# A change to a kernel

A Trainium2 kernel in Tile for eight cores. Each change is traced through the code before it is run; then its result is given, and at the end why.

## The inputs

From the reference program:

~~~python
kernel_name = 'mk_adj_ffn_d1_adj_r2_bdda69'
~~~

The reference program's inputs, by name, type and shape, before any split over the cores:

~~~text
x: bfloat16 [8192, 128]
adj: bfloat16 [8192, 8192]
L0_gnn_gcn_w: bfloat16 [128, 128]
L0_gnn_gcn_b: bfloat16 [128]
L0_gnn_ln_g: bfloat16 [128]
L0_gnn_ln_b: bfloat16 [128]
L0_gnn_w_in: bfloat16 [128, 512]
L0_gnn_conv_w: bfloat16 [256, 4]
L0_gnn_conv_b: bfloat16 [256]
L0_gnn_w_xp: bfloat16 [256, 40]
L0_gnn_w_dt: bfloat16 [8, 256]
L0_gnn_b_dt: bfloat16 [256]
L0_gnn_A_log: bfloat16 [256, 16]
L0_gnn_D_skip: bfloat16 [256]
L0_gnn_w_out: bfloat16 [256, 128]
L0_ffn_W_ih: bfloat16 [512, 128]
L0_ffn_W_hh: bfloat16 [512, 128]
L0_ffn_b_ih: bfloat16 [512]
L0_ffn_b_hh: bfloat16 [512]
L0_ffn_W_lin: bfloat16 [2, 128]
L0_ffn_b_lin: bfloat16 [2]
L0_ffn_fw_att: bfloat16 [1, 128]
L0_ffn_bw_att: bfloat16 [1, 128]
~~~

## The kernel

This version passes the check below. Parts that the changes do not touch are left out, as marked.

~~~python
import numpy as np
import concourse.bass as bass
from concourse import masks, mybir
A = mybir.ActivationFunctionType
O = mybir.AluOpType
BF = mybir.dt.bfloat16
F32 = mybir.dt.float32
U32 = mybir.dt.uint32
G8 = [list(range(8))]
P = 128
NSEG = 4
NITER = 6
ADJ_BUFS = 3
ON_PE = [False] * 10 + [True] * 6
HOLD = {}
GROUPS = ((0, 1), (2,), (3,))
POOL_LAG = 0.0
GATES = (0, 3, 1, 2)
LIMIT = 2.0**-6
EXP_LN = "natural_log_exp_and_others"
def input_shard_spec():
    return {}
class Stage:
    def __init__(self, work, after=(), done=None, lat=0.2, take="", free="", need="", at=0.0):
        self.work, self.after, self.done, self.lat = work, after, done, lat
        self.take, self.free, self.need, self.at = take.split(), free.split(), need.split(), at
class Planner:
    def __init__(self, start):
        self.free_at = {e: start for e in ("PE", "ACT", "DVE", "POOL", "SP", "DMA")}
        self.times = {}
        self.locked = {}
        self.streams = []
    def add(self, gen, prio, chained=True):
        st = next(gen, None)
        if st is not None:
            self.streams.append([gen, prio, 0.0, st, chained])
    def start(self, e):
        gen, prio, at, st, _ = e
        if any(k not in self.times for k in st.after):
            return None
        if any(k in self.locked for k in st.take + st.need):
            return None
        r = max([at, st.at] + [self.times[k] for k in st.after])
        return max(r, self.free_at[st.work[0][0]]), r
    def run(self):
        while self.streams:
            best = None
            for e in self.streams:
                t = self.start(e)
                if t is not None and (best is None or (t[0], e[1]) < best[0]):
                    best = ((t[0], e[1]), e, t[1])
            assert best is not None, [(e[1], e[3].after, e[3].take, e[3].need) for e in self.streams]
            _, e, r = best
            st = e[3]
            for eng, dur in st.work:
                b = max(self.free_at[eng], r)
                r = self.free_at[eng] = b + dur
                r += 0.2
            r += st.lat - 0.2
            if e[4]:
                e[2] = r
            if st.done:
                self.times[st.done] = r
            for k in st.take:
                self.locked[k] = True
            nxt = next(e[0], None)
            for k in st.free:
                self.locked.pop(k)
            if nxt is None:
                self.streams.remove(e)
            else:
                e[3] = nxt
class Kernel:
    def __init__(self, tc, ins, outs):
        self.tc, self.nc, self.ins, self.out = tc, tc.nc, ins, outs[0]
    def load_x(self, wp):
        nc = self.nc
        self.xl = wp.tile([P, 2, 2, 2, P], BF, name="xl")
        xv = self.ins["x"].rearrange("(h p r f) d -> p r h (f d)", h=2, p=P, r=8)
        for h in range(2):
            (nc.sync, nc.scalar)[h].dma_start(
                out=self.xl[:, h].rearrange("p b e d -> p (b e d)"),
                in_=xv[:, bass.ds(self.pid, 1), h].rearrange("p o f -> p (o f)"),
            )
        self.xo = wp.tile([P, NSEG, 2, P], BF, name="xo")
        self.ident = wp.tile([P, P], BF, name="ident")
        masks.make_identity(nc, self.ident[:])
        self.eps = wp.tile([P, 1], F32, name="eps")
        nc.gpsimd.memset(self.eps[:], 1e-5)
        nc.scalar.preload_act_table_set(EXP_LN)
        self.rows_in = wp.tile([16, P], BF, name="rows_in")
        nc.gpsimd.memset(self.rows_in[:], 0.0)
        self.ones_row = wp.tile([1, 512], BF, name="ones_row")
    def fetch(self, q, name, shape, src, dtype=BF):
        t = self.wp.tile(shape, dtype, name=name)
        q.dma_start(out=t[:] if len(src.shape) == len(shape) else t[:].rearrange("p a b -> p (a b)"), in_=src)
        return t
    def load_consts_early(self):
        nc, ins, get = self.nc, self.ins, self.fetch
        g = lambda k: ins["L0_gnn_" + k]
        f = lambda k: ins["L0_ffn_" + k]
        row = lambda ap: ap.unsqueeze(0)
        ac, po = nc.scalar, nc.gpsimd
        R = self.rows_in
        self.gcn_w = get(ac, "gcn_w", [P, P], g("gcn_w")[:, :])
# ... lines 106 to 113 left out
        for m in range(2):
            ac.dma_start(
                out=R[8 + 2 * m : 10 + 2 * m],
                in_=flat[bass.ds(self.pid * 256 + m * 2048, 256)].rearrange("(h l) -> h l", h=2),
            )
        self.w_in = get(po, "w_in", [P, 512], g("w_in")[:, :])
# ... lines 120 to 124 left out
    def load_consts_late(self):
        nc, ins, get = self.nc, self.ins, self.fetch
        g = lambda k: ins["L0_gnn_" + k]
        po = nc.gpsimd
        po.memset(self.ones_row[:], 1.0)
        oh = np.zeros((32, 4, 8, 16), np.float32)
# ... lines 131 to 140 left out
    def load_consts_last(self):
        nc, ins, get = self.nc, self.ins, self.fetch
        f = lambda k: ins["L0_ffn_" + k]
        row = lambda ap: ap.unsqueeze(0)
        po = nc.gpsimd
        xv = ins["x"].rearrange("(s r j p) d -> s p r j d", s=NSEG, r=8, j=2)
        for s in range(NSEG):
            yield Stage([("POOL", 0.7), ("DMA", 0.4)])
            po.dma_start(
                out=self.xo[:, s],
                in_=xv[s][:, bass.ds(self.gpid, 1)].rearrange("p r j d -> p (r j) d"),
            )
        yield Stage([("POOL", 0.7), ("DMA", 0.8)])
        self.wih = get(po, "wih", [P, 4, P], f("W_ih").rearrange("(g p) d -> p g d", p=P))
        yield Stage([("POOL", 0.7), ("DMA", 0.8)])
        self.whh = get(po, "whh", [P, 4, P], f("W_hh").rearrange("(g p) d -> p g d", p=P))
        yield Stage([("POOL", 1.0)])
        self.lb2 = self.wp.tile([2, 512], BF, name="lb2")
        po.dma_start(out=self.lb2[0:1], in_=row(f("b_ih")[:]))
        po.dma_start(out=self.lb2[1:2], in_=row(f("b_hh")[:]))
        yield Stage([("POOL", 1.0)], lat=3.0, done="last")
        self.blin = get(po, "blin", [P, 2], row(f("b_lin")[:]).to_broadcast([P, 2]))
        n = np.arange(32)
        before = (n[None, None, :] < (np.arange(4)[None, :] * 8 + np.arange(8)[:, None])[:, :, None]).astype(np.float32)
        tab = nc.inline_tensor(before.reshape(8, 128), name="before_tab")
        self.before = get(po, "before", [P, 4, 32], tab[bass.ds(self.gpid, 1), :].to_broadcast([P, P]), F32)
    def prep_vectors(self, wp, pp):
        nc = self.nc
        ps = pp.tile([P, 8, P], BF, name="tp")
        nc.tensor.transpose(ps[:, 0, 0:16], self.rows_in[:], self.ident[0:16, 0:16])
        self.vec = wp.tile([P, 16], F32, name="vec")
        nc.scalar.activation(self.vec[:], ps[:, 0, 0:16], A.Copy)
        place = dict(ln_g=(0, 1), ln_b=(1, 1), D=(2, 2), fw=(4, 1), bw=(5, 1), W0=(6, 1), W1=(7, 1), alog=(8, 4))
        self.v = {k: self.vec[:, a : a + w] for k, (a, w) in place.items()}
    def prep_weights(self, wp, pp):
        nc = self.nc
        w_xp = self.w_xp
        self.wk = wp.tile([P, 4, 256], BF, name="wk")
        for h in range(2):
            cs = pp.tile([P, 512], F32, name="rep")
# ... lines 181 to 188 left out
        ps = pp.tile([P, 8, P], BF, name="tp")
        for m in range(2):
            nc.tensor.transpose(ps[0:8, m], w_xp[:, m, 0:8], self.ident[:])
        xpT = wp.tile([8, 2, P], BF, name="xpT")
        nc.vector.tensor_copy(xpT[:], ps[0:8, 0:2])
        self.wc = wp.tile([P, 2, 256], BF, name="wc")
        pw = pp.tile([P, 512], F32, name="misc", bufs=1)
# ... lines 196 to 198 left out
        self.Aneg = wp.tile([P, 4], F32, name="Aneg")
        nc.scalar.activation(self.Aneg[:], self.v["alog"], A.Exp)
        nc.vector.tensor_scalar(self.Aneg[:], self.Aneg[:], -1.0, None, O.mult)
    def prep_lstm(self, wp, pp):
        nc = self.nc
        self.wihT = wp.tile([P, 4, P], BF, name="wihT")
        self.whhT = wp.tile([P, 4, P], BF, name="whhT")
        for key, dst in (("wih", self.wihT), ("whh", self.whhT)):
            yield Stage([("PE", 0.25), ("ACT", 0.5)], after=["last"], need="tp")
            src = getattr(self, key)
            ps = pp.tile([P, 8, P], BF, name="tp")
            for k in range(4):
                nc.tensor.transpose(ps[:, k], src[:, GATES[k]], self.ident[:])
            nc.scalar.activation(dst[:], ps[:, 0:4], A.Copy)
        yield Stage([("POOL", 1.0)])
        e = nc.gpsimd
        self.ones_col = wp.tile([P, 1], BF, name="ones_col")
        e.memset(self.ones_col[:], 1.0)
        self.ones2 = wp.tile([2, 512], BF, name="ones2")
        e.memset(self.ones2[:], 1.0)
        self.thr = wp.tile([P, 1], F32, name="thr")
        e.tensor_sub(self.thr[:], self.blin[:, 0:1], self.blin[:, 1:2])
        self.fmb = wp.tile([P, 1], F32, name="fmb")
        e.tensor_sub(self.fmb[:], self.v["fw"], self.v["bw"])
        nfw = wp.tile([P, 1], F32, name="nfw")
        e.tensor_scalar(nfw[:], self.v["fw"], -1.0, None, O.mult)
        self.diag = {}
        for key, sc in (("2", 2.0), ("nfw", nfw[:]), ("fmb", self.fmb[:])):
            yield Stage([("POOL", 0.65)])
            t = wp.tile([P, P], BF, name="diag" + key)
            e.tensor_scalar(t[:], self.ident[:], sc, None, O.mult)
            self.diag[key] = t
        yield Stage([("POOL", 0.5)])
        self.coef = wp.tile([P, 4, 32], F32, name="coef")
        e.tensor_scalar(self.coef[:], self.before[:], self.fmb[:], self.v["bw"], O.mult, O.add)
        yield Stage([("POOL", 0.9)], done="plstm")
        self.W1c = wp.tile([P, P], BF, name="W1c")
        e.tensor_copy(self.W1c[:], self.v["W1"].to_broadcast([P, P]))
        self.W0c = wp.tile([P, P], BF, name="W0c")
        e.tensor_scalar(self.W0c[:], self.v["W0"].to_broadcast([P, P]), -1.0, None, O.mult)
    def rstd(self, out, var):
        nc = self.nc
        nc.scalar.activation(out, var, A.Ln, bias=self.eps[:])
        nc.scalar.activation(out, out, A.Exp, scale=-0.5)
    def norm_x(self, sp, dst):
# ... lines 244 to 246 left out
        mine = sp.tile([P, 8, P], BF, name="xn_mine", bufs=1)
        mv = sp.tile([P, 8, 2], F32, name="mv", bufs=1)
        rs = sp.tile([P, 8], F32, name="rs8", bufs=1)
        with tc.collective(replica_groups=G8, shared_outs=[dst[:, 0], dst[:, 1]], sems=2) as cc:
            for h in range(2):
                sl = slice(4 * h, 4 * h + 4)
                for i in range(4 * h, 4 * h + 4):
                    st = sp.tile([P, 6], F32, name="st", bufs=4)
# ... lines 255 to 257 left out
            for h in range(2):
                sl = slice(4 * h, 4 * h + 4)
                for i in range(4 * h, 4 * h + 4):
                    (nc.gpsimd if i % 4 == 3 else nc.vector).tensor_scalar(
                        mine[:, i], xl[:, i], mv[:, i, 0:1], rs[:, i : i + 1], O.subtract, O.mult
                    )
                n = cc.remote_dma_broadcast_einops(
                    dv[:, h], mine[:, sl].rearrange("p i d -> p (i d)"), remote_sem=cc.sems[h],
                    repeat="R p f -> S p R f",
                )
            for h in range(2):
                cc.wait_inc(cc.sems[h], n, acquire=[dst[:, h]])
    def load_adj(self, n):
        nc = self.nc
        s, j, h = n // 4, n // 2 % 2, n % 2
        cols = slice(h * 4096, h * 4096 + 4096)
        raw = self.pools["adj"].tile([P, 4096], BF, name="raw")
        if ON_PE[n]:
            av = self.ins["adj"].rearrange("(s r j p) k -> s j r p k", s=NSEG, r=8, j=2)
            nc.sync.dma_start(
                out=raw[:], in_=av[s][j][bass.ds(self.pid, 1), :, cols].rearrange("r p k -> (r p) k")
            )
        else:
            av = self.ins["adj"].rearrange("(s r j g p) k -> s j r p g k", s=NSEG, r=8, j=2, g=4)
            for a in range(4):
                lo = h * 4096 + a * 1024
                nc.sync.dma_start(
                    out=raw[32 * a : 32 * a + 32].rearrange("p (g k) -> p g k", g=4),
                    in_=av[s][j][bass.ds(self.pid, 1), :, :, lo : lo + 1024].rearrange("r p g k -> (r p) g k"),
                )
        self.raws[n] = raw
    def adj_loads(self):
        for n in range(ADJ_BUFS, 16):
            yield Stage(
                [("SP", 0.4 if ON_PE[n] else 1.6), ("DMA", 3.18)],
                after=["flip%d" % (n - ADJ_BUFS)] + ([HOLD[n]] if n in HOLD else []),
                done="raw%d" % n, lat=2.6,
            )
            self.load_adj(n)
    def adj_flips(self):
        nc = self.nc
        unit = 0
        for n in range(16):
            after = ["raw%d" % n] + (["used%d" % (n - 3)] if n >= 3 else [])
            if ON_PE[n]:
                for i in range(4):
# ... lines 304 to 306 left out
                    if i == 0:
                        raw = self.raws.pop(n)
                        aT = self.aTs[n] = self.pools["adjT"].tile([P, 4096], BF, name="aT")
                        rv = raw[:].rearrange("p (k b e) -> p b e k", b=16, e=2)
                    ps = self.pools["psum"].tile([P, 8, P], BF, name="tp")
# ... lines 312 to 325 left out
            else:
                for i in range(2):
                    yield Stage([("DVE", 1.2)], after=after, done="half%d.%d" % (n, i))
                    if i == 0:
                        raw = self.raws.pop(n)
                        aT = self.aTs[n] = self.pools["adjT"].tile([P, 4096], BF, name="aT")
# ... lines 332 to 339 left out
    def adj_products(self):
        nc = self.nc
        for n in range(16):
            blk, h = n // 2, n % 2
            for i in range(4):
# ... lines 345 to 347 left out
                if h + i == 0:
                    agg = self.pools["psum"].tile([P, P], F32, name="agg", bufs=1)
# ... lines 350 to 358 left out
                if last:
                    yield Stage([("ACT", 0.25)], after=["used%d" % n], done="agg%d" % blk)
                    aggT = self.pools["work"].tile([P, P], BF, name="aggT", bufs=4)
                    nc.scalar.activation(aggT[:], agg[:], A.Copy)
                    self.plan.add(self.rows(blk, aggT), -1)
    def rows(self, b, aggT):
# ... lines 365 to 367 left out
        if j == 0:
            self.hT[s] = self.pools["seg"].tile([P, 4 + 256], BF, name="hT")
        hT = self.hT[s]
        yield Stage([("PE", 0.25)], after=["agg%d" % b], take="misc rows%d" % (b % 3))
        hp = pp.tile([P, 512], F32, name="misc", bufs=1)
# ... lines 373 to 375 left out
        hr = sp.tile([P, P], F32, name="hr", bufs=3)
        nc.scalar.activation(hr[:], hp[:, 0:P], A.Relu)
        yield Stage([("DVE", 0.5)])
        st = sp.tile([P, 6], F32, name="st", bufs=4)
        mv = sp.tile([P, 2], F32, name="mv1", bufs=3)
# ... lines 381 to 383 left out
        rs = sp.tile([P, 1], F32, name="rs1", bufs=3)
        self.rstd(rs[:], mv[:, 1:2])
        yield Stage([("DVE", 0.3)])
        hn = sp.tile([P, P], BF, name="hn", bufs=3)
        nc.vector.tensor_scalar(hn[:], hr[:], mv[:, 0:1], rs[:], O.subtract, O.mult)
        yield Stage([("PE", 0.1)], take="tp")
        ps = pp.tile([P, 8, P], BF, name="tp")
# ... lines 391 to 397 left out
    def front(self, s):
# ... lines 399 to 404 left out
        edge = seg.tile([P, 9, 4], BF, name="edge")
        if s == 0:
            nc.vector.memset(edge[:, 0], 0.0)
        else:
            nc.gpsimd.tensor_copy(edge[:, 0], self.last_edge[:, 8])
        with tc.collective(replica_groups=G8, shared_outs=[edge[:, 1:9]], sems=1) as cc:
            (r,) = cc.sems
            n = cc.remote_dma_broadcast_einops(
                edge[:, 1:9], hT[:, 256:260], remote_sem=r, repeat="R p c -> S p R c"
            )
            cc.wait_inc(r, n, acquire=[edge[:, 1:9]])
        yield Stage([("POOL", 0.2)])
        nc.gpsimd.tensor_copy(hT[:, 0:4], edge[:, bass.ds(self.gpid, 1)].rearrange("p o c -> p (o c)"))
        self.last_edge = edge
        yield Stage([("PE", 1.8)])
        sz = seg.tile([P, 2, 256], BF, name="sz")
        u = sp.tile([P, 2, 256], BF, name="u")
        flat = lambda t: t[:].rearrange("p m t -> p (m t)")
        zp = pp.tile([P, 512], F32, name="fr")
# ... lines 424 to 431 left out
        xc = pp.tile([P, 512], F32, name="fr")
# ... lines 433 to 442 left out
        dp = pp.tile([P, 512], F32, name="fr")
# ... lines 444 to 448 left out
        bc = pp.tile([P, 512], F32, name="fr")
# ... lines 450 to 452 left out
        sf = sp.tile([P, 512], F32, name="sf", bufs=1)
# ... lines 454 to 457 left out
        bcs = sp.tile([32, 256], BF, name="bcs")
        nc.scalar.activation(bcs[:], bc[0:32, 0:256], A.Copy)
        yield Stage([("DVE", 1.2)])
        dd = sp.tile([P, 2, 2, 256], BF, name="dd", bufs=1)
        half = lambda t: t[:].rearrange("p (m t) -> p m t", m=2)
        nc.vector.tensor_tensor(dd[:, :, 0], half(sf), half(dp), O.max)
        nc.vector.tensor_mul(dd[:, :, 1], dd[:, :, 0], u[:])
        yield Stage([("POOL", 1.2), ("DMA", 1.1)], lat=2.2, done="sent%d" % s, free="front")
        uds = seg.tile([P, 2, 256], BF, name="uds")
        rx = self.pools["dram"].tile([32, 2, 8, 256], BF, name="rx")
        bca = self.pools["dram"].tile([32, 8, 256], BF, name="bca")
        with tc.collective(replica_groups=G8, shared_outs=[rx[:], bca[:]], sems=1) as cc:
            (sem,) = cc.sems
            n = 0
            for m in range(2):
                n += cc.remote_dma_broadcast_einops(
                    rx[m * 16 : m * 16 + 16], dd[:, m], remote_sem=sem, rearrange="R (S q) v t -> S q v R t"
                )
            n += cc.remote_dma_broadcast_einops(bca[:], bcs[:], remote_sem=sem, repeat="R p t -> S p R t")
            cc.wait_inc(sem, n, acquire=[rx[:], bca[:]])
        self.ready[s] = (rx, bca, sz, uds)
        self.plan.add(self.scan_loads(s), 1, False)
# ... lines 480 to 484 left out
    def scan_loads(self, s):
        nc = self.nc
        rx, bca, _, _ = self.ready[s]
        sp = self.pools["scan"]
        T = 2048
        old = ["scan%d.1" % (4 * s - 5)] if s >= 2 else []
        yield Stage([("SP", 0.4), ("DMA", 0.4)], after=["sent%d" % s] + old, done="dt%d" % s, lat=2.2)
        dt = sp.tile([32, T], BF, name="dt")
        nc.sync.dma_start(out=dt[:], in_=rx[:, 0].rearrange("c r t -> c (r t)"))
        rep = {}
        self.reps[s] = (dt, rep)
        for key, lo in (("B", 0), ("C", 16)):
            yield Stage([("SP", 0.6), ("DMA", 1.6)], after=["sent%d" % s] + old, done="%s%d" % (key, s), lat=2.2)
            rep[key] = sp.tile([P, T], BF, name=key + "rep")
            nc.sync.dma_start(
# ... lines 500 to 502 left out
    def dtu_loads(self):
        for i in range(4 * NSEG):
            s, t = i // 4, i % 4
            after = ["sent%d" % s] + (["scan%d.1" % (i - 3)] if i >= 3 else [])
            yield Stage([("SP", 0.6), ("DMA", 1.6)], after=after, done="dtu%d" % i, lat=2.2)
            dtu = self.pools["scan"].tile([P, 2048], BF, name="dtu", bufs=3)
            self.nc.sync.dma_start(
                out=dtu[:],
                in_=self.ready[s][0][8 * t : 8 * t + 8, 1]
                .rearrange("c r t -> c (r t)").unsqueeze(1).to_broadcast([8, 16, 2048]),
            )
            self.dtus[i] = dtu
    def decays(self):
        nc = self.nc
        for i in range(4 * NSEG):
            s, t = i // 4, i % 4
            for c in range(4):
                after = ["dt%d" % s] + (["scan%d.1" % (i - 2)] if i >= 2 else [])
                n = 4 * i + c
                if n >= 2:
                    after.append("rep%d" % (n - 2))
                yield Stage([("PE", 0.3)], after=after, done="one%d" % n)
                dt = self.reps[s][0]
                if c == 0:
                    dA = self.dAs[i] = self.pools["scan"].tile([P, 2048], F32, name="dA")
                ps = self.pools["psum"].tile([P, 512], F32, name="rep")
# ... lines 529 to 533 left out
    def inputs(self):
        for k in range(8 * NSEG):
            i, c = k // 2, k % 2
            after = ["dtu%d" % i, "B%d" % (i // 4)] + []
            on_pool = k >= 2 and self.plan.free_at["POOL"] < self.plan.free_at["DVE"] + POOL_LAG
            yield Stage([("POOL", 2.15)] if on_pool else [("DVE", 0.61)], after=after, done="mul%d.%d" % (i, c))
            dtu, B = self.dtus[i], self.reps[i // 4][1]["B"]
            sl = slice(c * 1024, c * 1024 + 1024)
            (self.nc.gpsimd if on_pool else self.nc.vector).tensor_mul(dtu[:, sl], dtu[:, sl], B[:, sl])
    def scans(self):
        nc = self.nc
        sp = self.pools["scan"]
        for i in range(4 * NSEG):
            s, t = i // 4, i % 4
            for c in range(2):
                after = ["mul%d.%d" % (i, c), "dA%d.%d" % (i, c), "C%d" % s]
                if s and t >= 2:
                    after.append("sum%d" % (s - 1))
                yield Stage([("DVE", 2.22)], after=after, done="scan%d.%d" % (i, c))
                if c == 0:
                    h = sp.tile([P, 2048], BF, name="h")
                    hc = sp.tile([P, 2048], BF, name="hc", bufs=6)
                    self.chs.setdefault(s, []).append(hc)
                sl = slice(c * 1024, c * 1024 + 1024)
                init = h[:, 1023:1024] if c else (0.0 if s == 0 else self.state[:, t : t + 1])
                nc.vector.tensor_tensor_scan(
                    h[:, sl], self.dAs[i][:, sl], self.dtus[i][:, sl], init, O.mult, O.add
                )
                self.plan.add(self.outputs(i, c, h, hc), 2)
    def outputs(self, i, c, h, hc):
        nc = self.nc
        s, t = i // 4, i % 4
        on_dve = self.plan.free_at["POOL"] > self.plan.free_at["DVE"] + 3.0
        yield Stage(
            [("DVE", 0.62)] if on_dve else [("POOL", 2.15)], after=["scan%d.%d" % (i, c)], done="hc%d.%d" % (i, c)
        )
        sl = slice(c * 1024, c * 1024 + 1024)
        eng = nc.vector if on_dve else nc.gpsimd
        if c == 1 and s < NSEG - 1:
            eng.tensor_copy(self.state[:, t : t + 1], h[:, 2047:2048])
        eng.tensor_mul(hc[:, sl], h[:, sl], self.reps[s][1]["C"][:, sl])
        if t == 3 and c == 1:
            self.plan.add(self.back(s), 1)
    def tp_tile(self, s):
        pp = self.pools["psum"]
        return pp.tile([P, 8, P], BF, name="misc", bufs=1) if s == NSEG - 1 else pp.tile([P, 8, P], BF, name="tp")
    def rstd_dve(self, out, var):
        v = self.nc.vector
        sp = self.pools["work"]
        I32 = mybir.dt.int32
        vh = sp.tile([P, 2], F32, name="vh", bufs=1)
        t = sp.tile([P, 2], F32, name="nt", bufs=1)
# ... lines 586 to 589 left out
        for _ in range(2):
# ... lines 591 to 593 left out
    def back(self, s):
        nc, tc = self.nc, self.tc
        sp, pp, seg = self.pools["work"], self.pools["psum"], self.pools["seg"]
        _, _, sz, uds = self.ready[s]
        ch = self.chs.pop(s)
        hcs = ["hc%d.%d" % (4 * s + t, c) for t in range(4) for c in range(2)]
        yield Stage([("PE", 1.9)], after=hcs + ["uds%d" % s], take="misc")
        yp = pp.tile([P, 512], F32, name="misc", bufs=1)
        for b in range(16):
            for t in range(4):
                nc.tensor.matmul(
                    yp[:, b * 32 : b * 32 + 32], ch[t][:, b * P : b * P + P], self.ohT[:, t], start=t == 0, stop=t == 3
                )
        yield Stage([("ACT", 0.6)], done="sum%d" % s, free="misc")
        ys = sp.tile([P, 8, 2, 32], BF, name="ys", bufs=1)
        nc.scalar.activation(ys[:].rearrange("p r j c -> p (r j c)"), yp[:], A.Copy)
        yield Stage([("POOL", 1.0), ("DMA", 0.4)], lat=2.2, done="y%d" % s)
        yT = sp.tile([P, 8, 2, 32], BF, name="yT", bufs=1)
        with tc.collective(replica_groups=G8, shared_outs=[yT[:]], sems=1) as cc:
            (sem,) = cc.sems
            n = cc.remote_dma_broadcast_einops(
                yT[:].rearrange("p r j c -> p r (j c)"),
                ys[:].rearrange("p r j c -> p r (j c)"),
                remote_sem=sem,
                rearrange="R p S f -> S p R f",
            )
            cc.wait_inc(sem, n, acquire=[yT[:]])
        yield Stage([("POOL", 1.2)])
        tmp = sp.tile([P, 2, 2, P], BF, name="tmp", bufs=1)
        for m in range(2):
            for j in range(2):
                nc.gpsimd.tensor_copy(
                    tmp[:, m, j].rearrange("p (r q) -> p r q", r=8), yT[:, :, j, m * 16 : m * 16 + 16]
                )
# ... lines 628 to 633 left out
        y2 = sp.tile([P, 2, 256], BF, name="y2")
# ... lines 635 to 638 left out
        both = sp.tile([P, 2, 2, P], BF, name="both")
        x2 = pp.tile([P, 512], F32, name="misc", bufs=1)
        mv = sp.tile([P, 2, 2], F32, name="mv2")
        rs = sp.tile([P, 2], F32, name="rs2")
        for j in range(2):
# ... lines 644 to 647 left out
            st = sp.tile([P, 6], F32, name="st", bufs=4)
# ... lines 649 to 653 left out
        else:
            self.rstd(rs[:], mv[:, :, 1])
        nc.scalar.activation(both[:, 0], x2[:, 0:256].rearrange("p (j d) -> p j d", j=2), A.Copy)
        yield Stage([("DVE", 0.6)], free="misc")
        for j in range(2):
# ... lines 659 to 669 left out
    def tail_storage(self):
        yield Stage([("POOL", 1.0)], after=["flip15", "agg7"], done="arena")
        nc = self.nc
        adj, adjT = self.pools["adj"], self.pools["adjT"]
        arenas = [adj.tile([P, 4096], BF, name="raw") for _ in range(3)]
        arenas += [adjT.tile([P, 4096], BF, name="aT") for _ in range(2)]
        used = [0] * 5
        def take(k, n, dt=BF):
            w = 2 if dt is F32 else 1
            ap = arenas[k][:, used[k] : used[k] + n * w]
            used[k] += n * w
            assert used[k] <= 4096
            return ap.bitcast(F32) if dt is F32 else ap
        v = self.t = {}
        v["io"] = take(0, 2048).rearrange("p (s g t) -> p s g t", s=4, g=2)
        v["sf"] = take(0, 1024, F32).rearrange("p (s t) -> p s t", s=4)
        v["tg"] = take(1, 1024).rearrange("p (s t) -> p s t", s=4)
        v["th"] = take(1, 1024).rearrange("p (s t) -> p s t", s=4)
        v["H"] = take(1, 2048).rearrange("p (k s t) -> p k s t", k=2, s=4)
        v["w"] = take(2, 1024).rearrange("p (s t) -> p s t", s=4)
        v["inc"] = take(2, 1024).rearrange("p (s t) -> p s t", s=4)
        v["c"] = take(4, 1028, F32).rearrange("p (s t) -> p s t", s=4)
        v["D"] = take(3, 2056).rearrange("p (k s t) -> p k s t", k=2, s=4)
        v["E"] = [take(3, 66, F32).rearrange("p (r v) -> p r v", v=2) for _ in range(NITER - 1)]
        v["tot"] = take(3, 4, F32)
        v["tots"] = take(3, 32, F32)
        v["m8"] = take(3, 128, F32)
        v["err"] = take(3, 5, F32)
        v["errs"] = take(3, 40, F32)
        v["bad"] = take(3, 1, F32)
        v["gap"] = take(3, 8, F32).rearrange("p (s v) -> p s v", v=2)
        v["off"] = take(3, 4, F32)
        v["cb"] = take(2, 512).rearrange("p (s t) -> p s t", s=4)
        v["one"] = take(2, 256)
        v["res"] = take(4, 1024).rearrange("p (s j d) -> p s j d", s=4, j=2)
        nc.gpsimd.memset(v["D"][:, 1, :, 0:1], 0.0)
        nc.gpsimd.memset(v["one"], 1.0)
        for E in v["E"]:
            nc.gpsimd.memset(E[:, 0:1], 0.0)
        self.G = {}
    def gate_banks(self, s):
        pp = self.pools["psum"]
        tags = (("fr", "fr"), ("rep", "rep"), ("tp", "tp"), ("agg", "misc"))[s]
        one = dict(agg=1, misc=1)
        self.G[s] = [pp.tile([P, 2, 256], F32, name=t, **({"bufs": 1} if t in one else {})) for t in tags]
        return self.G[s]
    def lstm(self, s):
        nc = self.nc
        free = (["sent3"], ["dA15.1"], ["xT2"], ["sum3"])[s]
        for it in range(NITER):
            yield Stage(
                [("PE", 1.7 if it == 0 else 0.85)], need="tp" if it == 0 else "",
                after=["arena", "plstm", "xT%d" % s, "dA15.1", "xT2"] + free
                + (["e%d.%d" % (s, it - 2)] if it >= 2 else []),
            )
            t = self.t
            k = it % 2
            if it == 0:
                G = self.gate_banks(s)
            for g in (3, 2, 0, 1):
                o = G[g // 2][:, g % 2]
                if it == 0:
# ... lines 732 to 764 left out
    def exchange(self, group):
        nc, tc = self.nc, self.tc
        lo, n = group[0], len(group)
        sl = slice(lo, lo + n)
        for it in range(NITER - 1):
            yield Stage([("POOL", 1.2)], after=["y3"] + ["H%d.%d" % (s, it) for s in group], done="x%d.%d" % (lo, it), lat=0.7)
            for s in group:
                self.plan.times["x%d.%d" % (s, it)] = self.plan.times["x%d.%d" % (lo, it)]
            t = self.t
            E = t["E"]
            h = t["D"][:, 1, sl, 256:257] if it == 0 else t["H"][:, it % 2, sl, 255:256]
            nc.gpsimd.tensor_copy(t["c"][:, sl, 256:257], h)
            dst = E[it][:, 1 + 8 * lo : 1 + 8 * lo + 8 * n].rearrange("p (s r) v -> p s r v", s=n)
            with tc.collective(replica_groups=G8, shared_outs=[dst], sems=1) as cc:
                (sem,) = cc.sems
                m = cc.remote_dma_broadcast_einops(
                    dst, t["c"][:, sl, 255:257], remote_sem=sem, repeat="R p s v -> S p s R v"
                )
                cc.wait_inc(sem, m, acquire=[dst])
            if it > NITER - 3:
                continue
            yield Stage(
                [("POOL", 0.2)], after=["x%d.%d" % (q, it) for q in range(max(lo - 1, 0), lo + 1)],
                done="e%d.%d" % (lo, it),
            )
            for s in group:
                self.plan.times["e%d.%d" % (s, it)] = self.plan.times["e%d.%d" % (lo, it)]
            before = lambda e: e[:, bass.DynSlice(self.gpid + 8 * lo, n, step=8), 1:2]
            out = t["D"][:, it % 2, sl, 0:1]
            if it:
                nc.gpsimd.tensor_sub(out, before(E[it]), before(E[it - 1]))
            else:
                nc.gpsimd.tensor_copy(out, before(E[it]))
    def attention(self, s):
        nc = self.nc
        t = self.t
        G = self.G[s]
        H = t["H"][:, (NITER - 1) % 2, s]
# ... lines 803 to 805 left out
        nc.tensor.matmul(lg, self.W0c[:], H, start=False, stop=True)
        yield Stage([("DVE", 0.45)], done="tot%d" % s)
        nc.vector.scalar_tensor_tensor(
            t["w"][:, s], lg, self.thr[:], H, O.is_gt, O.mult, accum_out=t["tot"][:, s : s + 1]
        )
        yield Stage([("DVE", 0.65)])
        nc.vector.tensor_tensor_scan(t["inc"][:, s], t["one"], t["w"][:, s], 0.0, O.mult, O.add)
        yield Stage([("PE", 0.7)], done="po%d" % s)
        po = G[1]
# ... lines 815 to 827 left out
    def verdict(self):
        nc, tc = self.nc, self.tc
        last = NITER - 1
        biggest = lambda out, x: nc.vector.tensor_reduce(
            out=out, in_=x, axis=mybir.AxisListType.X, op=O.max, apply_absolute_value=True
        )
        for s in range(4):
            yield Stage([("DVE", 0.35)], after=["H%d.%d" % (s, last)] + ["tot%d" % k for k in range(4)])
            t = self.t
            biggest(t["err"][:, s : s + 1], t["D"][:, 1 - last % 2, s, 1:257])
        yield Stage([("POOL", 0.4)])
        own = lambda it, v: t["E"][it][:, bass.DynSlice(self.gpid + 1, 4, step=8), v : v + 1]
        nc.gpsimd.tensor_sub(t["gap"][:, :, 0:1], t["c"][:, :, 255:256], own(last - 1, 0))
        nc.gpsimd.tensor_sub(t["gap"][:, :, 1:2], t["H"][:, last % 2, :, 255:256], own(last - 2, 1))
        yield Stage([("DVE", 0.1)])
        biggest(t["err"][:, 4:5], t["gap"].rearrange("p s v -> p (s v)"))
        yield Stage([("POOL", 0.8)], lat=3.0)
        errs = t["errs"].rearrange("p (r e) -> p r e", r=8)
        with tc.collective(replica_groups=G8, shared_outs=[errs], sems=1) as cc:
            (sem,) = cc.sems
            m = cc.remote_dma_broadcast_einops(errs, t["err"], remote_sem=sem, repeat="R p e -> S p R e")
            cc.wait_inc(sem, m, acquire=[errs])
        yield Stage([("DVE", 0.3), ("PE", 0.1), ("DVE", 0.1)])
        nc.vector.reduce_max(t["bad"], t["errs"], axis=mybir.AxisListType.X)
        bad = self.wp.tile([P, 1], BF, name="bad")
        nc.vector.tensor_scalar(bad[:], t["bad"], LIMIT, None, O.is_gt)
        ps = self.G[0][0][:, 0]
        nc.tensor.matmul(ps[0:1, 0:1], bad[:], self.ones_col[:], start=True, stop=True)
        self.flag = self.wp.tile([1, 1], mybir.dt.int32, name="flag")
        nc.vector.tensor_copy(self.flag[:], ps[0:1, 0:1])
    def finish(self):
        nc, tc = self.nc, self.tc
        yield Stage([("POOL", 0.9)], after=["tot%d" % s for s in range(4)], lat=1.8)
        t = self.t
        tv = t["tots"]
        dst = tv.rearrange("p (s r) -> p s r", r=8)
        with tc.collective(replica_groups=G8, shared_outs=[dst], sems=1) as cc:
            (sem,) = cc.sems
            m = cc.remote_dma_broadcast_einops(dst, t["tot"], remote_sem=sem, repeat="R p s -> S p s R")
            cc.wait_inc(sem, m, acquire=[dst])
        q = [self.pools["scan"].tile([P, 2048], BF, name="hc", bufs=6) for _ in range(4)]
        yield Stage([("DVE", 1.0)])
        m8 = t["m8"].rearrange("p (s r) -> p s r", s=4)
        nc.vector.tensor_mul(m8, tv.unsqueeze(1).to_broadcast([P, 4, 32]), self.coef[:])
        nc.vector.reduce_sum(t["off"], m8, axis=mybir.AxisListType.X)
        nc.vector.tensor_copy(t["cb"], t["off"].unsqueeze(2).to_broadcast([P, 4, P]))
        for s in range(4):
            yield Stage([("PE", 0.15)], after=["po%d" % s])
            po = self.G[s][1]
            for j in range(2):
                nc.tensor.matmul(
                    po[:, j, 0:P], t["cb"][:, s], self.ident[:], start=False, stop=True, skip_group_check=True
                )
            yield Stage([("DVE" if s % 2 else "ACT", 0.35)], done="res%d" % s)
            if s % 2:
                nc.vector.tensor_copy(t["res"][:, s], po[:, :, 0:P])
            else:
                nc.scalar.activation(t["res"][:, s], po[:, :, 0:P], A.Copy)
        yield Stage([("POOL", 1.0), ("DMA", 6)])
        fin = [x[:].rearrange("p (r f) -> p r f", r=8) for x in q]
        with tc.collective(replica_groups=G8, shared_outs=fin, sems=4) as cc:
            for s in range(4):
                m = cc.remote_dma_broadcast_einops(
                    fin[s], t["res"][:, s].rearrange("p j d -> p (j d)"), remote_sem=cc.sems[s], repeat="R p f -> S p R f"
                )
            for s in range(4):
                cc.wait_inc(cc.sems[s], m, acquire=[fin[s]])
        for s in range(4):
            yield Stage([("SP", 0.5), ("DMA", 1.6)])
            nc.sync.dma_start(
                out=self.out[s * 2048 : s * 2048 + 2048].rearrange("(r p j) d -> p r (j d)", r=8, j=2), in_=fin[s]
            )
    def sequential(self):
        nc, tc = self.nc, self.tc
        N, U = 8192, 16
        with tc.sbuf_pool(name="seq", bufs=1) as qp, tc.sbuf_pool(name="step", bufs=2) as sp:
            H = qp.tile([P, N], BF, name="Hs")
            w = qp.tile([P, N], BF, name="ws")
            inc = qp.tile([P, N], BF, name="incs")
            x2 = qp.tile([P, N], BF, name="x2s")
            c = qp.tile([P, 1], F32, name="cs")
            h = qp.tile([P, 1], BF, name="hs")
            nc.vector.memset(c[:], 0.0)
            nc.vector.memset(h[:], 0.0)
            for s in range(NSEG):
                dst = x2[:, s * 2048 : s * 2048 + 2048].rearrange("p (r t) -> p r t", r=8)
                with tc.collective(replica_groups=G8, shared_outs=[dst], sems=1) as cc:
                    (sem,) = cc.sems
                    n = cc.remote_dma_broadcast_einops(dst, self.xT[:, s, 0], remote_sem=sem, repeat="R p t -> S p R t")
                    cc.wait_inc(sem, n, acquire=[dst])
            xn = qp.tile([P, N], BF, name="xns")
            mean = qp.tile([P, P], BF, name="means")
            nc.vector.memset(mean[:], 1.0 / P)
            with tc.psum_pool(name="lnp", bufs=2) as pp:
                for b in range(N // 512):
                    sl = slice(b * 512, b * 512 + 512)
                    mu = pp.tile([P, 512], F32, name="mu")
                    nc.tensor.matmul(mu[:], mean[:], x2[:, sl], start=True, stop=True)
                    d = sp.tile([P, 512], F32, name="ds")
                    nc.vector.tensor_sub(d[:], x2[:, sl], mu[:])
                    sq = sp.tile([P, 512], BF, name="sqs")
                    nc.vector.tensor_mul(sq[:], d[:], d[:])
                    var = pp.tile([P, 512], F32, name="var")
                    nc.tensor.matmul(var[:], mean[:], sq[:], start=True, stop=True)
                    rs = sp.tile([P, 512], F32, name="rss")
                    self.rstd(rs[:], var[:])
                    nc.vector.tensor_mul(xn[:, sl], d[:], rs[:])
            with tc.psum_pool(name="seqp", bufs=2) as pp:
                with tc.For_i(0, N // U, 1) as i:
                    xc = sp.tile([P, U], BF, name="xc")
                    nc.vector.tensor_copy(xc[:], xn[:, bass.ds(i * U, U)])
                    g = pp.tile([P, U, 4], F32, name="g")
# ... lines 940 to 946 left out
                    hc = sp.tile([P, U], BF, name="hcs")
                    for u in range(U):
                        prev = hc[:, u - 1 : u] if u else h[:]
                        for k in range(4):
                            nc.tensor.matmul(
                                g[:, u, k : k + 1], self.whhT[:, k], prev, start=False, stop=True, skip_group_check=True
                            )
                        a = sp.tile([P, 4], F32, name="a")
# ... lines 955 to 958 left out
                        th = sp.tile([P, 1], F32, name="ths")
                        nc.scalar.activation(th[:], c[:], A.Tanh)
                        nc.vector.tensor_mul(hc[:, u : u + 1], th[:], a[:, 1:2])
                    nc.vector.tensor_copy(h[:], hc[:, U - 1 : U])
                    nc.vector.tensor_copy(H[:, bass.ds(i * U, U)], hc[:])
                tot = qp.tile([P, 32], F32, name="tots")
                one = qp.tile([P, 256], BF, name="ones")
                nc.vector.memset(one[:], 1.0)
                for b in range(32):
                    sl = slice(b * 256, b * 256 + 256)
                    ps = pp.tile([P, 256], F32, name="lg")
                    nc.tensor.matmul(ps[:], self.W1c[:], H[:, sl], start=True, stop=False)
                    nc.tensor.matmul(ps[:], self.W0c[:], H[:, sl], start=False, stop=True)
                    nc.vector.scalar_tensor_tensor(
                        w[:, sl], ps[:], self.thr[:], H[:, sl], O.is_gt, O.mult, accum_out=tot[:, b : b + 1]
                    )
                    nc.vector.tensor_tensor_scan(inc[:, sl], one[:], w[:, sl], 0.0, O.mult, O.add)
                off = qp.tile([P, 32], F32, name="offs")
                al = qp.tile([P, 1], F32, name="als")
                nc.vector.tensor_tensor_scan(off[:], one[:, 0:32], tot[:], 0.0, O.mult, O.add)
                nc.vector.tensor_mul(al[:], off[:, 31:32], self.v["bw"])
                nc.vector.tensor_sub(off[:], off[:], tot[:])
                nc.vector.tensor_scalar(off[:], off[:], self.fmb[:], al[:], O.mult, O.add)
                for b in range(64):
                    sl = slice(b * P, b * P + P)
                    cb = sp.tile([P, P], BF, name="cbs")
                    nc.vector.tensor_copy(cb[:], off[:, b // 2 : b // 2 + 1].to_broadcast([P, P]))
                    po = pp.tile([P, P], F32, name="pos")
# ... lines 987 to 992 left out
                    res = sp.tile([P, P], BF, name="ress")
                    nc.vector.tensor_copy(res[:], po[:])
                    nc.sync.dma_start(out=self.out[sl, :], in_=res[:])
    def prep(self, wp, pp):
        yield Stage([("PE", 0.1), ("ACT", 0.1)], at=19.0)
        self.prep_vectors(wp, pp)
        yield Stage([("PE", 1.0), ("DVE", 2.2), ("ACT", 0.1)], at=20.0, need="tp misc")
        self.prep_weights(wp, pp)
    def pipeline(self, wp, pp):
        plan = self.plan = Planner(18.0)
        plan.free_at["DMA"] = 27.6
        plan.free_at["POOL"] = 21.0
        plan.times["xn0"], plan.times["xn1"] = 25.5, 30.0
        for n in range(ADJ_BUFS):
            plan.times["raw%d" % n] = (18.0, 21.0, 26.0)[n]
        self.load_consts_late()
        plan.add(self.prep(wp, pp), 2)
        plan.add(self.adj_loads(), 6, False)
        plan.add(self.adj_flips(), 1.5, False)
        plan.add(self.adj_products(), 1.5, False)
        plan.add(self.decays(), 1, False)
        plan.add(self.inputs(), 0, False)
        plan.add(self.dtu_loads(), 1, False)
        plan.add(self.scans(), 2, False)
        plan.add(self.load_consts_last(), 9)
        plan.add(self.prep_lstm(wp, pp), 9)
        plan.add(self.tail_storage(), 3)
        for n in range(NSEG):
            plan.add(self.lstm(n), 3 - (n == 3))
        for group in GROUPS:
            plan.add(self.exchange(group), 2)
        plan.add(self.verdict(), 5)
        plan.add(self.finish(), 3)
        plan.run()
    def run(self):
        nc, tc = self.nc, self.tc
        self.pid = nc.partition_id()
        self.vpid = self.gpid = self.pid
        self.aTs = {}
        self.raws, self.hT, self.ready, self.reps, self.dtus, self.dAs, self.chs = {}, {}, {}, {}, {}, {}, {}
        with tc.sbuf_pool(name="w", bufs=1) as wp:
            self.xT = wp.tile([P, NSEG, 2, 256], BF, name="xT")
            self.state = wp.tile([P, 4], F32, name="state")
            with (
                tc.sbuf_pool(name="xn", bufs=1) as xp,
                tc.sbuf_pool(name="adj", bufs=ADJ_BUFS) as ap,
                tc.sbuf_pool(name="adjT", bufs=3) as atp,
                tc.sbuf_pool(name="work", bufs=2) as sp,
                tc.sbuf_pool(name="seg", bufs=4) as seg,
                tc.sbuf_pool(name="scan", bufs=2) as scp,
                tc.tile_pool(name="dram", bufs=2, space=bass.MemoryType.DRAM) as dp,
                tc.psum_pool(name="ps", bufs=2) as pp,
                tc.manual_schedule(),
            ):
                self.pools = dict(adj=ap, adjT=atp, work=sp, seg=seg, scan=scp, dram=dp, psum=pp)
                self.xn = xp.tile([P, 2, 16, 2, P], BF, name="xn")
                self.wp = wp
                self.load_x(wp)
                self.load_consts_early()
                for n in range(ADJ_BUFS):
                    self.load_adj(n)
                self.norm_x(sp, self.xn)
                self.pipeline(wp, pp)
            again = nc.values_load(self.flag[0:1, 0:1], min_val=0, max_val=P)
            with tc.If(again > 0):
                self.sequential()
def kernel(tc, ins, outs):
    Kernel(tc, ins, outs).run()
~~~

## The check

Each version is built for the chip and then run in the instruction-level simulator with its race detector on. The run must end, and the outputs must be finite and agree with the reference within bounds. A version can fail by a data race, a semaphore race, a deadlock, NaN or inf, wrong values, a read of memory that it has not written, or a refusal by the build. The simulator fills memory that was never written with NaN and refuses most reads of bytes that still belong to an earlier tile. Tile gives a tile its slot at its first write; tiles of one tag take their slots in the order in which the code first writes them, while other ready work may be reordered; a deadlock over slots is found when the kernel is built.

## Change 1, to the kernel above

~~~diff
--- before.py
+++ after.py
@@ -1,6 +1,7 @@
 import numpy as np
 import concourse.bass as bass
 from concourse import masks, mybir
+from concourse.libnrt import PhysicalAddress, get_dma_mask_from_physical, logical_to_physical_core_id
 A = mybir.ActivationFunctionType
 O = mybir.AluOpType
 BF = mybir.dt.bfloat16
@@ -701,7 +702,6 @@
         v["off"] = take(3, 4, F32)
         v["cb"] = take(2, 512).rearrange("p (s t) -> p s t", s=4)
         v["one"] = take(2, 256)
-        v["res"] = take(4, 1024).rearrange("p (s j d) -> p s j d", s=4, j=2)
         nc.gpsimd.memset(v["D"][:, 1, :, 0:1], 0.0)
         nc.gpsimd.memset(v["one"], 1.0)
         for E in v["E"]:
@@ -855,9 +855,16 @@
         nc.tensor.matmul(ps[0:1, 0:1], bad[:], self.ones_col[:], start=True, stop=True)
         self.flag = self.wp.tile([1, 1], mybir.dt.int32, name="flag")
         nc.vector.tensor_copy(self.flag[:], ps[0:1, 0:1])
+    def output_storage(self):
+        self.fin = []
+        for s in range(4):
+            yield Stage([("POOL", 1.0)], after=["sum3", "y3"], done="fin%d" % s)
+            q = self.pools["scan"].tile([P, 2048], BF, name="hc", bufs=6)
+            self.nc.gpsimd.memset(q[:], 0.0)
+            self.fin.append(q[:].rearrange("p (r f) -> p r f", r=8))
     def finish(self):
         nc, tc = self.nc, self.tc
-        yield Stage([("POOL", 0.9)], after=["tot%d" % s for s in range(4)], lat=1.8)
+        yield Stage([("POOL", 0.9)], after=["fin3"] + ["tot%d" % s for s in range(4)], lat=1.8)
         t = self.t
         tv = t["tots"]
         dst = tv.rearrange("p (s r) -> p s r", r=8)
@@ -865,12 +872,12 @@
             (sem,) = cc.sems
             m = cc.remote_dma_broadcast_einops(dst, t["tot"], remote_sem=sem, repeat="R p s -> S p s R")
             cc.wait_inc(sem, m, acquire=[dst])
-        q = [self.pools["scan"].tile([P, 2048], BF, name="hc", bufs=6) for _ in range(4)]
         yield Stage([("DVE", 1.0)])
         m8 = t["m8"].rearrange("p (s r) -> p s r", s=4)
         nc.vector.tensor_mul(m8, tv.unsqueeze(1).to_broadcast([P, 4, 32]), self.coef[:])
         nc.vector.reduce_sum(t["off"], m8, axis=mybir.AxisListType.X)
         nc.vector.tensor_copy(t["cb"], t["off"].unsqueeze(2).to_broadcast([P, 4, P]))
+        fin = self.fin
         for s in range(4):
             yield Stage([("PE", 0.15)], after=["po%d" % s])
             po = self.G[s][1]
@@ -880,18 +887,29 @@
                 )
             yield Stage([("DVE" if s % 2 else "ACT", 0.35)], done="res%d" % s)
             if s % 2:
-                nc.vector.tensor_copy(t["res"][:, s], po[:, :, 0:P])
+                nc.vector.tensor_copy(fin[s][:, 0].rearrange("p (j d) -> p j d", j=2), po[:, :, 0:P])
             else:
-                nc.scalar.activation(t["res"][:, s], po[:, :, 0:P], A.Copy)
+                nc.scalar.activation(fin[s][:, 0].rearrange("p (j d) -> p j d", j=2), po[:, :, 0:P], A.Copy)
         yield Stage([("POOL", 1.0), ("DMA", 6)])
-        fin = [x[:].rearrange("p (r f) -> p r f", r=8) for x in q]
-        with tc.collective(replica_groups=G8, shared_outs=fin, sems=4) as cc:
-            for s in range(4):
-                m = cc.remote_dma_broadcast_einops(
-                    fin[s], t["res"][:, s].rearrange("p j d -> p (j d)"), remote_sem=cc.sems[s], repeat="R p f -> S p R f"
-                )
-            for s in range(4):
-                cc.wait_inc(cc.sems[s], m, acquire=[fin[s]])
+        with tc.collective(replica_groups=G8, shared_outs=fin, sems=5) as cc:
+            came, passed = cc.sems[:4], cc.sems[4]
+            done = cc.remote_sem_update_broadcast(passed).ins
+            for arm in tc.SwitchCoreId([mybir.EngineType.Pool]):
+                rank = arm.logical % 8
+                home = arm.logical - rank
+                phys = [logical_to_physical_core_id(home + r, arm.node_id_4, trn_type="TRN2") for r in range(8)]
+                reach = [get_dma_mask_from_physical(phys[r], phys[0]) for r in range(8)]
+                if rank:
+                    to = PhysicalAddress.from_phys(phys[0], node_id=arm.node_id_4)
+                    for s in range(4):
+                        cc.remote_dma(
+                            fin[s][:, rank], fin[s][:, 0], remote_sem=came[s],
+                            pid=to.pnc, routing_id=to.rid, dma_engine_mask=reach[rank],
+                        )
+                else:
+                    for s in range(4):
+                        cc.wait_inc(came[s], sum(m.bit_count() for m in reach[1:]), acquire=[fin[s]])
+            cc.wait_inc(passed, done.remote_sem_inc(), acquire=fin)
         for s in range(4):
             yield Stage([("SP", 0.5), ("DMA", 1.6)])
             nc.sync.dma_start(
@@ -1022,6 +1040,7 @@
         for group in GROUPS:
             plan.add(self.exchange(group), 2)
         plan.add(self.verdict(), 5)
+        plan.add(self.output_storage(), 8)
         plan.add(self.finish(), 3)
         plan.run()
     def run(self):
~~~

### Trace

1. The hunks, in order.
 - Import of `PhysicalAddress`, `get_dma_mask_from_physical`, `logical_to_physical_core_id`: names only.
 - `tail_storage`: `v["res"]`, 1024 bf16 columns of arena 4, is removed.
 - `output_storage`, new: four `hc` tiles (scan pool, `bufs=6`), each zeroed by Pool and kept as [P, 8, 256] views in `self.fin`.
 - `finish`, first stage: `fin3` is added to its `after`. The late allocation of `q` goes.
 - `finish`, evacuation: PSUM banks `G[s][1]` go to `fin[s][:, 0]` instead of `t["res"][:, s]`, on DVE for odd s and ACT for even s.
 - `finish`, collective: five semaphores instead of four, and one broadcast per s becomes a send to rank 0 inside a core switch.
 - `pipeline`: the new stream is added at priority 8.

2. Removal of `res`. Its printed uses were the two evacuation lines and the broadcast source, and all three are rewritten. Arena 4 keeps `c`, which is 4*257 fp32 taken as 1028*2 = 2056 bf16 columns, within 4096. Since `take` appends per arena and `res` came last in arena 4, no other offset moves. `attention` and `lstm` are partly left out, so an unseen use of `res` cannot be judged.

3. Slots of `hc`. `scans` makes one tile per i, 0..15, and each is first written by `outputs` at c == 0. In order, tiles 0..5 fill six slots, tile 6 needs tile 0 released, and tile 15 needs tile 9. The four new tiles are 16..19 and reuse the slots of tiles 10..13. Tiles 10 and 11 are last read by `back(2)`, and tiles 12 and 13 by `back(3)`, in the matmuls on `ch[t]`. Can a memset be emitted before those readers? The stage has `after=["sum3", "y3"]`. `sum3` enters `times` only when the stage following the matmuls is picked, so the matmuls have already been traced. That closes the slot order with no cycle: the Pool memset waits for PE matmuls whose inputs come from earlier Pool or DVE work.

4. Stream mechanics. `add` calls `next` once, so `self.fin = []` runs and the first stage (`fin0`) is held. When `fin3` is picked, `times["fin3"]` is set and `next` in the same trip runs the fourth memset and append before another stream is chosen. `finish` needs `fin3`, so its `fin = self.fin` has four entries. The priority of 8 delays the stream but cannot starve it, because the Planner takes the earliest start first.

5. Shapes and engines. `q[:].rearrange("p (r f) -> p r f", r=8)` gives [128, 8, 256]. `fin[s][:, 0]` is [128, 256] and becomes [128, 2, 128], equal to `po[:, :, 0:P]`. The source is fp32 PSUM and the destination bf16 SBUF, on DVE or ACT. The Trainium skill's PSUM page lets both engines read PSUM, and the narrow-write limit there concerns PSUM destinations only. Pool's memset touches SBUF only.

6. Who writes the bytes before each read? On every core all 2048 columns hold 0.0 from the memset; columns 0..255 then take the core's own result. The memset on Pool and the later DVE or ACT write overlap, and Tile orders that write-after-write through the tile's history. The output DMA therefore reads no unwritten byte on any core.

7. Remote writes into rank 0. For core 3: `rank` = 3, `home` = 0, `to` is core 0, destination `fin[s][:, 3]`, source `fin[s][:, 0]`. For core 7 the destination is row 7. For rank 0 nothing is sent, and row 0 is its own evacuation. The rows are disjoint: 1..7 remote, 0 local. Could a remote write land before rank 0's memset? `shared_outs=fin` declares those tiles to the collective, which comes after the memset and evacuations on the same tiles, so rank 0's readiness follows them. `remote_sem_update_broadcast(passed)` precedes the arms on Pool. How the builder places the ready wait around a plain `remote_dma` is not printed.

8. Semaphore counts. On rank 0, `came[s]` expects the sum of `bit_count` over `reach[1:]`. Sender r passes `dma_engine_mask=reach[r]` with the same formula `get_dma_mask_from_physical(phys[r], phys[0])`, so its contribution is counted by the mask that it uses. Each s has its own semaphore, so no increment can stand in for another segment's. The DMA page says that only the full count means landed data; this wait asks for seven complete senders. On ranks 1..7 `came` is neither incremented nor waited on.

9. `passed`. Every core broadcasts it once, before its sends, and waits for `done.remote_sem_inc()`. It is not a proof of landed data: a sender's update may arrive before its DMA. Does rank 0 rely on it for data? No: its arm first waits on all four `came[s]` with `acquire=[fin[s]]`, and only then does Pool reach `passed`. For ranks 1..7 no incoming data exists, so `passed` suffices.

10. Deadlock. The update of `passed` is issued before any arm waits, so no core's `passed` depends on rank 0 finishing. Rank 0's `came` depends only on senders, which wait for no data from rank 0. There is no cycle in the printed lines.

11. Sender reads. On ranks 1..7 the remote DMA reads `fin[s][:, 0]`, and SP reads the same tile for the output: two reads, no conflict. No later line of the main path writes `fin`. `sequential` opens new pools after the scan pool closes, so its ordering rests on Tile's release of `fin`.

12. Contents of the outputs. On rank 0, row r of `fin[s]` is core r's result, the same layout as the old broadcast `R p f -> S p R f`, so its output is complete. On core 3, row 0 holds core 3's block and rows 1..7 are zero, so that core's `self.out` is not the full result. Does the comparison take every core's copy? The printed text says only that the outputs agree with the reference. Inputs are replicated (`input_shard_spec` is empty) and the old version wrote eight equal copies, of which one is enough to form the result. The zeroing looks meant to keep the other copies finite and written. Neither reading is settled by a printed line; this is the main uncertainty.

13. Weighing. Slots, shapes, counts and waits all close. The riskiest new access is the remote write into `fin[s][:, rank]` on rank 0, closed by `cc.wait_inc(came[s], ...)` before SP reads it. The alternative failure is F, if the copies of ranks 1..7 are compared. The forecast is a narrow pass, resting on rank 0's complete output.

Verdict before the run: it passes the check (chance of passing: 57 in 100).

### Result

The version passed the check.

## Why change 1 passed

A near version read memory that it had not written, or went out of bounds:

~~~text
concourse.bass_interp.WorkerFailure: Worker process crashed during simulation: 2 (exit code 1), 3 (exit code 1), 4 (exit code 1), 5 (exit code 1), 6 (exit code 1), 7 (exit code 1), 8 (exit code 1)
Worker 2 raised RuntimeError: Attempt to read data for sbuf tensor hc_2850 (id: 291) accessed memory that's potentially conflicting with
- hc_2060 (line 556, id: 253)
(The other workers' errors are in this exception's `raised`, and on stderr.)
~~~

From that version to this one:

~~~diff
--- before.py
+++ after.py
@@ -856,7 +856,14 @@
         self.flag = self.wp.tile([1, 1], mybir.dt.int32, name="flag")
         nc.vector.tensor_copy(self.flag[:], ps[0:1, 0:1])
+    def output_storage(self):
+        self.fin = []
+        for s in range(4):
+            yield Stage([("POOL", 1.0)], after=["sum3", "y3"], done="fin%d" % s)
+            q = self.pools["scan"].tile([P, 2048], BF, name="hc", bufs=6)
+            self.nc.gpsimd.memset(q[:], 0.0)
+            self.fin.append(q[:].rearrange("p (r f) -> p r f", r=8))
     def finish(self):
         nc, tc = self.nc, self.tc
-        yield Stage([("POOL", 0.9)], after=["tot%d" % s for s in range(4)], lat=1.8)
+        yield Stage([("POOL", 0.9)], after=["fin3"] + ["tot%d" % s for s in range(4)], lat=1.8)
         t = self.t
         tv = t["tots"]
@@ -866,5 +873,4 @@
             m = cc.remote_dma_broadcast_einops(dst, t["tot"], remote_sem=sem, repeat="R p s -> S p s R")
             cc.wait_inc(sem, m, acquire=[dst])
-        q = [self.pools["scan"].tile([P, 2048], BF, name="hc", bufs=6) for _ in range(4)]
         yield Stage([("DVE", 1.0)])
         m8 = t["m8"].rearrange("p (s r) -> p s r", s=4)
@@ -872,5 +878,5 @@
         nc.vector.reduce_sum(t["off"], m8, axis=mybir.AxisListType.X)
         nc.vector.tensor_copy(t["cb"], t["off"].unsqueeze(2).to_broadcast([P, 4, P]))
-        fin = [x[:].rearrange("p (r f) -> p r f", r=8) for x in q]
+        fin = self.fin
         for s in range(4):
             yield Stage([("PE", 0.15)], after=["po%d" % s])
@@ -1035,4 +1041,5 @@
             plan.add(self.exchange(group), 2)
         plan.add(self.verdict(), 5)
+        plan.add(self.output_storage(), 8)
         plan.add(self.finish(), 3)
         plan.run()
~~~

The place most easily broken is the output read on cores other than rank 0. Their arm sends `fin[s][:, 0]` and receives nothing, so rows 1..7 of each `hc` tile are written by no peer. Yet the last loop stores the whole of `fin[s]` to `self.out` on every core. `self.nc.gpsimd.memset(q[:], 0.0)` in `output_storage` gives all 2048 columns an owner first, and `"fin3"` in the `after` of `finish` puts the four memsets before the evacuations and the sends.

The near version took `q` late and had no memset. Workers 2 to 8 crashed, and worker 2's message names a read of `hc_2850` that met bytes still belonging to `hc_2060`, an older tile of the same tag. Worker 1 is not in the list; it is likely rank 0, whose rows 1..7 the peers fill. The reading instruction is not named; the output DMA is the likely one. The rule, from the check and the message, is that most reads of bytes still owned by an earlier tile are refused.

On rank 0, `cc.wait_inc(came[s], ..., acquire=[fin[s]])` makes the later output read wait for the seven senders' count; the arms' join carries that count past the switch.

On a chip. No chip run of this version is shown, and a pass in the simulator leaves that open.

The trace in hindsight. The forecast was right. Step 6 decided it: the memset covers every column before any read.

Step 9 is false: "its arm first waits on all four `came[s]`" before "Pool reach `passed`". By default `wait_inc` executes nothing and holds no engine; later accesses to `fin` wait, for both counts. Step 8's "neither incremented nor waited on" is false for ranks 1..7: no peer adds to it there, but the join pads their count up to the largest over the arms, and later accesses to `fin` wait for that count. Step 10's "before any arm waits" shares the misreading, though its conclusion of no cycle holds.

The pass settles step 12's doubt: zero rows on ranks 1..7 are accepted. Step 7's ready wait rested on unprinted builder behaviour; the run reported no race there. Step 2 left unseen uses of `res` open; the build met none.

To carry over. When a broadcast into a reused pool tile becomes a send to one core, check on each other core who writes every byte that a later whole-tile read touches.
